# A change to a kernel

A Trainium2 kernel in raw Bass. Each change is traced through the code before it is run; then its result is given, and at the end why.

## The inputs

From the reference program:

~~~python
kernel_name = 'mk_hybrid_d2_jaxref_r8_187ce4'
~~~

The reference program's inputs, by name, type and shape:

~~~text
L0_attn_a_X: float32 [4, 512, 128]
L0_attn_a_Wq: float32 [128, 1024]
L0_attn_a_Wk: float32 [128, 256]
L0_attn_a_Wv: float32 [128, 256]
L0_attn_a_Wpost: float32 [1024, 128]
L0_attn_b_Wq: float32 [128, 256]
L0_attn_b_Wk: float32 [128, 256]
L0_attn_b_Wv: float32 [128, 128]
L0_attn_b_Wo: float32 [128, 128]
L0_attn_b_lambda_q1: float32 [8]
L0_attn_b_lambda_k1: float32 [8]
L0_attn_b_lambda_q2: float32 [8]
L0_attn_b_lambda_k2: float32 [8]
L0_attn_b_gamma: float32 [128]
L0_attn_b_beta: float32 [128]
L0_ffn_W_r: float32 [128, 128]
L0_ffn_W_k: float32 [128, 128]
L0_ffn_W_v: float32 [128, 128]
L0_ffn_mu_r: float32 [128]
L0_ffn_mu_k: float32 [128]
L1_attn_a_cpe1_w: float32 [128, 1, 3]
L1_attn_a_cpe1_b: float32 [128]
L1_attn_a_norm1_g: float32 [128]
L1_attn_a_norm1_b: float32 [128]
L1_attn_a_in_w: float32 [128, 128]
L1_attn_a_in_b: float32 [128]
L1_attn_a_actp_w: float32 [128, 128]
L1_attn_a_actp_b: float32 [128]
L1_attn_a_dwc_w: float32 [128, 1, 3]
L1_attn_a_dwc_b: float32 [128]
L1_attn_a_qk_w: float32 [128, 256]
L1_attn_a_qk_b: float32 [256]
L1_attn_a_lepe_w: float32 [128, 1, 3]
L1_attn_a_lepe_b: float32 [128]
L1_attn_a_out_w: float32 [128, 128]
L1_attn_a_out_b: float32 [128]
L1_attn_a_cpe2_w: float32 [128, 1, 3]
L1_attn_a_cpe2_b: float32 [128]
L1_attn_a_norm2_g: float32 [128]
L1_attn_a_norm2_b: float32 [128]
L1_attn_a_fc1_w: float32 [128, 512]
L1_attn_a_fc1_b: float32 [512]
L1_attn_a_fc2_w: float32 [512, 128]
L1_attn_a_fc2_b: float32 [128]
L1_attn_b_wq_w: float32 [128, 128]
L1_attn_b_wq_b: float32 [128]
L1_attn_b_wk_w: float32 [128, 128]
L1_attn_b_wk_b: float32 [128]
L1_attn_b_wv_w: float32 [128, 128]
L1_attn_b_wv_b: float32 [128]
L1_attn_b_wo_w: float32 [128, 128]
L1_attn_b_wo_b: float32 [128]
L1_ffn_w_router: float32 [128, 8]
L1_ffn_w_gating: float32 [128, 8]
L1_ffn_w_gate: float32 [8, 128, 512]
L1_ffn_w_up: float32 [8, 128, 512]
L1_ffn_w_down: float32 [8, 512, 128]
~~~

## The kernel

This version passes the check below. Parts that the changes do not touch are left out, as marked.

~~~python
from contextlib import ExitStack
import numpy as np
import concourse.bass as bass
from concourse import mybir
P = 128
C = 128
B = 4
T = 512
N = B * T
NT = N // P
TPC = T // P
HH = 4
D8 = 8
DA = 64
NE = 8
FF = 512
FB = FF // P
UNITS = HH * TPC
LEAD_A = 3
LEAD_N = 8
SPLIT8 = 3
ROWS8 = SPLIT8 * SPLIT8 * D8
SHIFT8 = 96
NSH = 2 * HH
EPS = 1e-5
F32 = mybir.dt.float32
BF16 = mybir.dt.bfloat16
ALU = mybir.AluOpType
ACT = mybir.ActivationFunctionType
AX = mybir.AxisListType
W_COLS = [
    ("a_wq", 1024), ("a_wk", 256), ("a_wv", 256), ("a_wpost", 1024),
    ("b_wq", 256), ("b_wk", 256), ("b_wv", 128), ("b_wo", 1024),
    ("c_wq", 128), ("c_wk", 128), ("c_wv", 128), ("c_wo", 512), ("c_vb", 128),
    ("f_wr", 128), ("f_wk", 128), ("f_wv", 128),
    ("m_in", 128), ("m_actp", 128), ("m_qk", 256), ("m_out", 128), ("m_fc1", 512), ("m_fc2", 512),
    ("e_route", 16), ("lam", 4 * D8),
]
K_COLS = [("ident", 128), ("mean", 128), ("rope", 128), ("ropeT", 128), ("block", 128), ("pick", 6)]
V_COLS = [
    "f_mur", "f_muk", "c_qb", "c_kb", "c_ob", "b_gamma", "b_beta",
    "cpe1_w0", "cpe1_w1", "cpe1_w2", "cpe1_b", "n1_g", "n1_b", "in_b", "actp_b",
    "dwc_w0", "dwc_w1", "dwc_w2", "dwc_b", "q_b", "k_b", "lepe_w0", "lepe_w1", "lepe_w2", "lepe_b",
    "out_b", "cpe2_w0", "cpe2_w1", "cpe2_w2", "cpe2_b", "n2_g", "n2_b",
    "fc1_b0", "fc1_b1", "fc1_b2", "fc1_b3", "fc2_b", "odd", "zero", "eps", "tiny",
]
LAMBDA_INIT = 0.8 - 0.6 * float(np.exp(-0.3 * 11))
def offsets(cols):
    at, out = 0, {}
    for name, n in cols:
        out[name] = (at, n)
        at += n
    return out, at
def few(g, n):
    return isinstance(g, int) and g < n
def run_groups(eng, ng, body, head=2, tail=2):
    loops = (ng - head - tail) // 3
    for g in range(head):
        body(g, g % 3, g // 3)
    with eng.Fori(0, loops) as t:
        for q in range(head, head + 3):
            body(3 * t + q, q % 3, t + q // 3)
    for g in range(3 * loops + head, ng):
        body(g, g % 3, g // 3)
def build(nc, x_in, wts, cst, vec, moe_w, stack_const, ident_bf, out):
    wofs, wn = offsets(W_COLS)
    kofs, kn = offsets(K_COLS)
    with ExitStack() as ctx:
        def sb(name, shape, dt=F32):
            return ctx.enter_context(nc.sbuf_tensor(name, shape, dt))
        sems = {}
        def sem(name):
            if name not in sems:
                sems[name] = ctx.enter_context(nc.semaphore(name))
            return sems[name]
        def dram(name, shape, dt):
            return nc.dram_tensor(name, shape, dt, kind="Internal").ap()
# ... lines 78 to 88 left out
        std = sb("std", [P, N])
# ... lines 90 to 98 left out
        osum = sq[:, 0:2 * T].rearrange("p (s t) -> p s t", s=2)
        osum3 = sq[:, 0:3 * T].rearrange("p (s t) -> p s t", s=3)
        n_inv = std[:, 2 * T:3 * T]
        onorm = std[:, 0:2 * T].rearrange("p (s t) -> p s t", s=2)
        maskrow = sq[:, N // 2:N].bitcast(BF16)
        mx = sb("mx", [P, UNITS])
# ... lines 105 to 109 left out
        ps = ctx.enter_context(nc.psum_tensor("ps", [P, 8, T], F32))
        def w(name, a=0, n=None):
            o, full = wofs[name]
            return wsb[:, o + a:o + a + (full - a if n is None else n)]
        def k(name):
            o, n = kofs[name]
            return ksb[:, o:o + n]
        def v(name):
            i = V_COLS.index(name)
            return vsb[:, i:i + 1]
        def ch(t, c):
            return t[:, c * T:(c + 1) * T]
        def bf_view(at, n):
            return arena[:, at:at + n // 2].bitcast(BF16)
# ... lines 124 to 148 left out
        def link(dve, ins):
            dchain[0] += 1
            ins.then_inc(sem("dve_chain"), 1)
            dve.wait_ge(sem("dve_chain"), dchain[0])
        def stage_end(eng, s):
            eng.drain().then_inc(sem("stage_done"), 1)
            eng.wait_ge(sem("stage_done"), 5 * s)
# ... lines 156 to 173 left out
        def ln_act(act, i, dst):
            for c in range(B):
                act.wait_ge(sem("ln_cent"), B * i + c + 1)
                nc.scalar.activation(ch(sq, c), ch(dst, c), ACT.Square).then_inc(sem("ln_sq"), 1)
            for c in range(B):
                act.wait_ge(sem("ln_var"), B * i + c + 1)
                nc.scalar.activation(dev[:, TPC * c:TPC * (c + 1)], bankB[c][:, 0:TPC], ACT.Sqrt, bias=v("eps")) \
                    .then_inc(sem("ln_std"), 1)
# ... lines 182 to 196 left out
        def conv_dve(dve, dst, src, c, center, left, right, bias):
            d, s = ch(dst, c), ch(src, c)
            link(dve, nc.vector.tensor_scalar(d, s, v(center), v(bias), ALU.mult, ALU.add))
            link(dve, nc.vector.scalar_tensor_tensor(d[:, 1:T], s[:, 0:T - 1], v(left), d[:, 1:T], ALU.mult, ALU.add))
            return nc.vector.scalar_tensor_tensor(d[:, 0:T - 1], s[:, 1:T], v(right), d[:, 0:T - 1],
                                                  ALU.mult, ALU.add)
        x_tok = sq[:, :].rearrange("p (t c) -> p t c", t=NT)
        def load_sp(sp):
            sp.dma_start(x_tok, x_in.rearrange("b (t p) c -> p (b t) c", p=P)).then_inc(sem("x_loaded"), 16)
            sp.dma_start(ksb[:, :], cst).then_inc(sem("const_loaded"), 16)
            sp.dma_start(vsb[:, :], vec).then_inc(sem("const_loaded"), 16)
            sp.dma_start(identb[:, :], ident_bf).then_inc(sem("const_loaded"), 16)
            sp.dma_start(wsb[:, :], wts).then_inc(sem("weights_loaded"), 16)
            sp.dma_start(moe[:, :, :, :], moe_w).then_inc(sem("moe_loaded"), 16)
            sp.wait_ge(sem("x_loaded"), 16)
            sp.wait_ge(sem("const_loaded"), 48)
        def load_pe(pe):
            pe.wait_ge(sem("x_loaded"), 16)
            pe.wait_ge(sem("const_loaded"), 48)
            for t in range(NT):
                nc.tensor.transpose(ps[:, t // TPC, (t % TPC) * P:(t % TPC + 1) * P], x_tok[:, t, :],
                                    k("ident")).then_inc(sem("x_turned"), 1)
        def load_act(act):
            for c in range(B):
                act.wait_ge(sem("x_turned"), TPC * (c + 1))
                nc.scalar.activation(ch(x, c), bankA[c], ACT.Copy).then_inc(sem("x_set"), 1)
        NQA, NKA = 8, 2
        NPA = NQA + NKA
        def aproj_pe(pe):
            ln_pe(pe, 0, x)
            pe.wait_ge(sem("weights_loaded"), 16)
            for b in range(B):
                pe.wait_ge(sem("ln_out"), b + 1)
                for j in range(NPA):
# ... lines 231 to 233 left out
                    if n >= 8:
                        pe.wait_ge(sem("a_lo"), n - 7)
                    lhs = w("a_wq", j * P, P) if j < NQA else w("a_wk", (j - NQA) * P, P)
                    nc.tensor.matmul(ps[:, n % 8, :], lhs, ch(xn, b), start=True, stop=True).then_inc(sem("a_proj"), 1)
            for t in range(NT):
                n = NPA * B + t
                if t < 8:
                    pe.wait_ge(sem("a_lo"), n - 7)
                else:
                    pe.wait_ge(sem("a_vset"), t - 7)
                nc.tensor.matmul(ps[:, n % 8, 0:HH * DA], xn[:, t * P:(t + 1) * P], w("a_wv"), start=True,
                                 stop=True).then_inc(sem("a_vproj"), 1)
        def aproj_act(act):
            ln_act(act, 0, xn)
            for n in range(NPA * B):
                act.wait_ge(sem("a_proj"), n + 1)
                if n >= 4:
                    act.wait_ge(sem(f"a_put{n % 4}"), 16 * (n // 4))
                    act.wait_ge(sem("a_lo"), n - 3)
                nc.scalar.activation(parts_out[:, n % 4, 0, :], ps[:, n % 8, :], ACT.Copy).then_inc(sem("a_hi"), 1)
            for t in range(NT):
                act.wait_ge(sem("a_vproj"), t + 1)
                nc.scalar.activation(v_wide[:, t, :], ps[:, (NPA * B + t) % 8, 0:HH * DA],
                                     ACT.Copy).then_inc(sem("a_vset"), 1)
        def aproj_dve(dve):
            ln_dve(dve, 0, x, xn)
            for n in range(NPA * B):
                dve.wait_ge(sem("a_hi"), n + 1)
                if n >= 4:
                    dve.wait_ge(sem(f"pool_put{n % 4}"), 16 * (n // 4))
                nc.vector.tensor_tensor(parts_out[:, n % 4, 1, :], ps[:, n % 8, :], parts_out[:, n % 4, 0, :],
                                        ALU.subtract).then_inc(sem("a_lo"), 1)
        def a_store(eng, part, ready, put):
            for n in range(NPA * B):
                b, j = n // NPA, n % NPA
                eng.wait_ge(sem(ready), n + 1)
                if j < NQA:
                    dst = a_q[HH * b + j // 2, part, :, 2 * (j % 2):2 * (j % 2) + 2, :].rearrange("d h t -> h d t")
                else:
                    g = HH * b + 2 * (j - NQA)
                    dst = a_k[g:g + 2, part, :, :]
                eng.dma_start(dst, parts_out[:, n % 4, part, :]).then_inc(sem(f"{put}{n % 4}"), 16)
        def aproj_sp(sp):
            a_store(sp, 0, "a_hi", "a_put")
            for t in range(NT):
                sp.wait_ge(sem("a_vset"), t + 1)
                b, i = t // TPC, t % TPC
                sp.dma_start(a_v[HH * b:HH * b + HH, :, i, :].rearrange("g p d -> p g d"),
                             v_wide[:, t, :].rearrange("p (g d) -> p g d", g=HH)).then_inc(sem("a_vput"), 16)
            for i in range(4):
                sp.wait_ge(sem(f"a_put{i}"), 16 * NPA * B // 4)
            sp.wait_ge(sem("a_vput"), 16 * NT)
        def aproj_pool(pool):
            for c in range(B):
                pool.wait_ge(sem("ln_out"), c + 1)
                nc.gpsimd.tensor_tensor(ch(x, c), ch(x, c), ch(xn, c), ALU.add).then_inc(sem("x_plus_n"), 1)
            a_store(pool, 1, "a_lo", "pool_put")
            for i in range(4):
                pool.wait_ge(sem(f"pool_put{i}"), 16 * NPA * B // 4)
        NGA = 16
        def aload(sp, g, m):
            s = sem(f"a_got{m}")
            sp.dma_start(st_a[m], a_q[bass.ds(g, 1), 0].rearrange("g d h t -> g d (h t)").broadcast_to([2, DA, HH * T])).then_inc(s, 16)
            sp.dma_start(st_b[m][0:DA], a_q[bass.ds(g, 1), 1].rearrange("g d h t -> (g d) h t")).then_inc(s, 16)
            sp.dma_start(ka[m], a_k[bass.ds(g, 1)].rearrange("g a d t -> (g a d) t")).then_inc(s, 16)
            sp.dma_start(st_c[m][0:DA], a_k[bass.ds(g, 1), 0].rearrange("g d t -> d g t")
                         .broadcast_to([DA, HH, T])).then_inc(s, 16)
            sp.dma_start(va[m][:, :, DA:2 * DA], a_v[bass.ds(g, 1)].rearrange("g p k d -> (g p) k d")).then_inc(s, 16)
        def a_sp(sp):
# ... lines 303 to 306 left out
            aload(sp, 1, 1)
            def body(g, m, o):
                if isinstance(g, int) and g + 2 >= NGA:
                    return
                if not (isinstance(g, int) and g == 0):
                    sp.wait_ge(sem("a_av"), UNITS * g)
                aload(sp, g + 2, (m + 2) % 3)
            run_groups(sp, NGA, body)
            sp.wait_ge(sem("a_sel"), 48)
        def a_pe(pe):
            def pass1(m, u, slot):
                h, i = u // TPC, u % TPC
                q = slice(i * P, (i + 1) * P)
                nc.tensor.matmul(score[slot], st_a[m][:, h, q], ka[m], start=True, stop=False)
                nc.tensor.matmul(score[slot], st_b[m][0:DA, h, q], st_c[m][0:DA, h, :], start=False,
                                 stop=True).then_inc(sem("a_s"), 1)
            def values(g, m, u, first):
                h, i = u // TPC, u % TPC
                pe.wait_ge(sem("a_exp"), UNITS * g + u + 1)
                if i == 0 and not (first and h < 2):
                    pe.wait_ge(sem("a_oset"), HH * g + h - 1)
                o = DA if h % 2 == 0 else 0
                nc.tensor.matmul(o_bank[h % 2], va[m][:, i, o:o + P], pbuf[:, u % 4, :], start=(i == 0),
                                 stop=(i == TPC - 1)).then_inc(sem("a_av"), 1)
            def turn_sums(g, pair):
                pe.wait_ge(sem("a_oset"), HH * g + 2 * pair + 2)
                for i in range(TPC):
                    for j in range(2):
                        last = nc.tensor.matmul(sh_bank[:, 2 * i + j:2 * i + j + 1], osum[:, j, i * P:(i + 1) * P],
                                                k("pick")[:, HH + j:HH + j + 1], start=True, stop=True)
                last.then_inc(sem("a_sums"), 1)
            def spread(g, pair):
                pe.wait_ge(sem("a_rec"), 2 * g + pair + 1)
                for i in range(TPC):
                    for j in range(2):
                        last = nc.tensor.matmul(sh_bank[DA * j:DA * j + DA, i * P:(i + 1) * P],
                                                rsum[:, 2 * i + j:2 * i + j + 1].broadcast_to([P, DA]), k("ident"),
                                                start=True, stop=True)
                last.then_inc(sem("a_spread"), 1)
            def project(g, m, pair, first):
                if pair == 0:
                    pe.wait_ge(sem("a_wset"), g + 1)
                    if not first:
                        pe.wait_ge(sem("a_add"), g)
                pe.wait_ge(sem("a_norm"), HH * g + 2 * pair + 2)
                nc.tensor.matmul(pr_bank, wog[:, m, pair * P:(pair + 1) * P], onorm[:, pair, :],
                                 start=(pair == 0), stop=(pair == 1)).then_inc(sem("a_pr"), 1)
            def turn_shift(g):
                pe.wait_ge(sem("a_shift"), g + 1)
                for i in range(TPC):
                    last = nc.tensor.matmul(sh_bank[0:NSH, i * P:(i + 1) * P], shift[:, i, :, :], identb[:, :],
                                            start=True, stop=True)
                last.then_inc(sem("a_turn"), 1)
            pe.wait_ge(sem("a_got0"), 80)
            for u in range(UNITS + LEAD_A):
# ... lines 362 to 366 left out
                pass1(u // UNITS, u % UNITS, u % 2)
            def body(g, m, o):
                first = isinstance(g, int) and g == 0
                if first:
                    pe.wait_ge(sem("a_sel"), 48)
                    pe.wait_ge(sem("a_ones"), 1)
                for u in range(UNITS):
                    h, i = u // TPC, u % TPC
                    ahead, u1 = 1 + (u + LEAD_A) // UNITS, (u + LEAD_A) % UNITS
                    if not (isinstance(g, int) and g + ahead >= NGA):
                        if u1 == 0:
                            pe.wait_ge(sem(f"a_got{(m + 2) % 3}"), 80 * (o + (m + 2) // 3 + 1))
                        pe.wait_ge(sem("a_max"), UNITS * (g + ahead) + u1 - 1)
                        pass1((m + ahead) % 3, u1, u1 % 2)
                    if i == 0:
                        pe.wait_ge(sem("a_shset"), HH * g + h + 1)
                    if not (first and u < 2):
                        pe.wait_ge(sem("a_exp"), UNITS * g + u - 1)
                    q = slice(i * P, (i + 1) * P)
                    nc.tensor.matmul(tscore[u % 2], ka[m][:, q], st_a[m][:, h, :], start=True, stop=False)
                    nc.tensor.matmul(tscore[u % 2], st_c[m][0:DA + NSH, h, q], st_b[m][0:DA + NSH, h, :],
                                     start=False, stop=True).then_inc(sem("a_t"), 1)
                    if u >= 1:
                        values(g, m, u - 1, first)
                    elif not first:
                        values(g - 1, (m + 2) % 3, UNITS - 1, False)
                    if not first and u == 3:
                        pe.wait_ge(sem("a_shset"), HH * g + HH)
                        turn_sums(g - 1, 1)
                    if not first and u == 5:
                        spread(g - 1, 1)
                    if not first and u == 7:
                        project(g - 1, (m + 2) % 3, 1, first)
                    if u == 11:
                        if first:
                            pe.wait_ge(sem("a_shset"), HH)
                        turn_sums(g, 0)
                    if u == 13:
                        spread(g, 0)
                    if u == 15:
                        project(g, m, 0, first)
                        if not (isinstance(g, int) and g == NGA - 1):
                            turn_shift(g + 1)
# ... lines 410 to 414 left out
        def a_act(act):
            def shifts(g, m):
                act.wait_ge(sem("a_turn"), g + 1)
                for h in range(HH):
                    nc.scalar.activation(st_b[m][DA:DA + NSH, h, :], sh_bank[0:NSH, :], ACT.Copy) \
                        .then_inc(sem("a_shset"), 1)
            shifts(0, 0)
            def copy_out(g, h, first):
                act.wait_ge(sem("a_av"), UNITS * g + TPC * h + TPC)
                if not (first and h < 2):
                    act.wait_ge(sem("a_norm"), HH * g + h - 1)
                nc.scalar.activation(osum[:, h % 2, :], o_bank[h % 2], ACT.Copy).then_inc(sem("a_oset"), 1)
            def body(g, m, o):
                first = isinstance(g, int) and g == 0
                for u in range(UNITS):
                    act.wait_ge(sem("a_t"), UNITS * g + u + 1)
                    if not (first and u < 4):
                        act.wait_ge(sem("a_av"), UNITS * g + u - 3)
                    nc.scalar.activation(pbuf[:, u % 4, :], tscore[u % 2], ACT.Exp, scale=DA ** -0.5) \
                        .then_inc(sem("a_exp"), 1)
                    if u == 1 and not first:
                        copy_out(g - 1, 3, False)
                    if u == 7:
                        copy_out(g, 0, first)
                    if u == 9:
                        copy_out(g, 1, first)
                    if u == 14:
                        copy_out(g, 2, first)
                if not (isinstance(g, int) and g == NGA - 1):
                    shifts(g + 1, (m + 1) % 3)
            run_groups(act, NGA, body)
            copy_out(NGA - 1, 3, False)
        def a_dve(dve):
            def row_max(n, u):
                dve.wait_ge(sem("a_s"), n)
                h, i = u // TPC, u % TPC
                nc.vector.reduce_max(mx[:, i * HH + h:i * HH + h + 1], score[u % 2], AX.X).then_inc(sem("a_max"), 1)
            def negate(n, g):
                dve.wait_ge(sem("a_max"), n)
                m3 = mx[:, :].rearrange("p (i h) -> p i h", i=TPC)
                nc.vector.tensor_scalar(shift[:, :, 0, :], m3, -1.0, None, ALU.mult).then_inc(sem("a_shift_hi"), 1)
                dve.wait_ge(sem("a_shift_hi"), g + 1)
                nc.vector.scalar_tensor_tensor(shift[:, :, 1, :], m3, -1.0, shift[:, :, 0, :], ALU.mult,
                                               ALU.subtract).then_inc(sem("a_shift"), 1)
                dve.wait_ge(sem("a_shift"), g + 1)
            def add(g):
                dve.wait_ge(sem("a_pr"), 2 * g + 2)
                at = (g // HH) * T
                nc.vector.tensor_tensor(x[:, bass.ds(at, T)], x[:, bass.ds(at, T)], pr_bank, ALU.add) \
                    .then_inc(sem("a_add"), 1)
            def recip(g, pair):
                dve.wait_ge(sem("a_sums"), 2 * g + pair + 1)
                nc.vector.reciprocal(rsum[:, 0:2 * TPC], sh_bank[:, 0:2 * TPC]).then_inc(sem("a_rec"), 1)
            def norm(g, pair, first):
                dve.wait_ge(sem("a_spread"), 2 * g + pair + 1)
                if not first:
                    dve.wait_ge(sem("a_pr"), 2 * g + pair - 1)
                for j in range(2):
                    r = slice(DA * j, DA * j + DA)
                    nc.vector.tensor_tensor(onorm[r, pair, :], osum[r, j, :], sh_bank[r, :], ALU.mult) \
                        .then_inc(sem("a_norm"), 1)
            for u in range(UNITS + LEAD_A):
                if u == UNITS:
                    negate(UNITS, 0)
                row_max(u + 1, u % UNITS)
            def body(g, m, o):
                first = isinstance(g, int) and g == 0
                for u in range(UNITS):
                    ahead, u1 = 1 + (u + LEAD_A) // UNITS, (u + LEAD_A) % UNITS
                    if not (isinstance(g, int) and g + ahead >= NGA):
                        row_max(UNITS * (g + ahead) + u1 + 1, u1)
                        if u1 == UNITS - 1:
                            negate(UNITS * (g + 2), g + 1)
                    if not first and u == 4:
                        recip(g - 1, 1)
                    if not first and u == 6:
                        norm(g - 1, 1, isinstance(g, int) and g == 1)
                    if not first and u == 8:
                        add(g - 1)
                    if u == 12:
                        recip(g, 0)
                    if u == 14:
                        norm(g, 0, first)
            run_groups(dve, NGA, body)
            recip(NGA - 1, 1)
            norm(NGA - 1, 1, False)
            add(NGA - 1)
        def a_pool(pool):
            for m in range(3):
                nc.gpsimd.memset(va[m][:, :, 0:DA], 1.0)
                last = nc.gpsimd.memset(va[m][:, :, 2 * DA:3 * DA], 1.0)
            last.then_inc(sem("a_ones"), 1)
            def body(g, m, o):
                if not (isinstance(g, int) and g < 3):
                    pool.wait_ge(sem("a_pr"), 2 * g - 4)
                kv = g % HH
                nc.gpsimd.tensor_copy(wog[:, m, :], wsb[:, bass.ds(kv * (2 * P) + wofs["a_wpost"][0], 2 * P)]) \
                    .then_inc(sem("a_wset"), 1)
            run_groups(pool, NGA, body, 3, 0)
        class Narrow:
            def __init__(self, n, ln, tensors, groups_per_batch, heads, bias, masked, before):
                self.n, self.ln, self.tensors, self.gpb = n, ln, tensors, groups_per_batch
                self.heads, self.bias, self.masked = heads, bias, masked
                self.ng = B * groups_per_batch
                self.before = before
                self.pool_base = 4 * NPA * B if before is None else before.pool_base + 4 * before.np
                self.np = 2 * tensors * B
            def s(self, name):
                return sem(f"n_{name}")
            def base(self, name):
                if self.before is None:
                    return 0
                e = self.before
                if name[:3] == "got":
                    return 96 * len(range(int(name[3]), e.ng, 3))
                if name[:3] == "put":
                    return 32 * (e.np // 4)
                once = {"mask": 1, "maskput": 16, "rows": 96, "ones": 1, "vproj": NT, "vset": NT}
                if name in once:
                    return once[name]
                if name in ("proj", "full", "rest", "mid", "hi", "lo"):
                    return e.np
                return e.ng * {"s": UNITS, "max": UNITS, "t": UNITS, "exp": UNITS, "shset": HH, "av": TPC,
                               "gath": 16, "recput": 16, "recgot": 16}.get(name, 1)
            def proj(self, idx):
                b, j = idx // (2 * self.tensors), idx % (2 * self.tensors)
                kind, tj = ("q", j) if j < self.tensors else ("k", j - self.tensors)
                return b, kind, tj
            def proj_pe(self, pe):
# ... lines 544 to 560 left out
                def middle(idx):
                    act.wait_ge(self.s("rest"), self.base("rest") + idx + 1)
                    nc.scalar.activation(parts_out[:, idx % 4, 1, :], ch(pb[1], idx % 4), ACT.Copy) \
                        .then_inc(self.s("mid"), 1)
# ... lines 565 to 574 left out
            def proj_dve(self, dve):
# ... lines 576 to 586 left out
                for t in range(NT):
                    dve.wait_ge(self.s("vproj"), self.base("vproj") + t + 1)
                    src = ps[:, 6 + t % 2, 0:C]
                    if self.n == "c":
                        nc.vector.tensor_tensor(v_narrow[:, t, :], src, w("c_vb"), ALU.add).then_inc(self.s("vset"), 1)
                    else:
                        nc.vector.tensor_copy(v_narrow[:, t, :], src).then_inc(self.s("vset"), 1)
                if self.masked:
                    dve.wait_ge(sem("ln_out"), B * self.ln + B)
                    nc.vector.tensor_scalar(maskrow[0:1, :], xn[0:1, :], 0.0, -3e38, ALU.is_equal, ALU.mult) \
                        .then_inc(self.s("mask"), 1)
                else:
                    nc.vector.memset(maskrow[0:1, :], 0.0).then_inc(self.s("mask"), 1)
                    lam = w("lam").rearrange("p (a d) -> p a d", a=4)
# ... lines 601 to 612 left out
            def proj_sp(self, sp):
                for idx in range(self.np):
                    b, kind, tj = self.proj(idx)
                    dst = n_q if kind == "q" else n_k
                    g = self.gpb * b + HH * tj
                    for part, ready in ((0, "hi"), (1, "mid")):
# ... lines 619 to 632 left out
            def proj_pool(self, pool):
                for m in range(3):
                    last = nc.gpsimd.memset(vn[m][:, :, :, :], 1.0)
                if not self.masked:
                    for c in range(B):
                        last = nc.gpsimd.memset(ch(acc_narrow, c), 0.0)
                last.then_inc(self.s("ones"), 1)
                for idx in range(self.np):
                    pool.wait_ge(self.s("mid"), self.base("mid") + idx + 1)
                    pool.wait_ge(sem(f"pool_put{idx % 4}"), self.pool_base + 16 * (idx // 4))
                    nc.gpsimd.tensor_tensor(parts_out[:, idx % 4, 2, :], ch(pb[1], idx % 4), parts_out[:, idx % 4, 1, :],
                                            ALU.subtract).then_inc(self.s("lo"), 1)
                    b, kind, tj = self.proj(idx)
                    dst = n_q if kind == "q" else n_k
                    g = self.gpb * b + HH * tj
                    pool.wait_ge(self.s("lo"), self.base("lo") + idx + 1)
# ... lines 649 to 665 left out
            def invert(self, sp, g, m):
                sp.wait_ge(self.s("oset"), self.base("oset") + g + 1)
                sp.dma_start(rsum, osum3[D8:P:32, m, :]) \
                    .then_inc(self.s("gath"), 16)
                sp.wait_ge(self.s("rec"), self.base("rec") + g + 1)
                sp.dma_start(n_rec.rearrange("j (c k) -> (j c) k", k=UNITS), rsum).then_inc(self.s("recput"), 16)
                sp.wait_ge(self.s("recput"), self.base("recput") + 16 * (g + 1))
                sp.dma_start(n_inv, n_rec.unsqueeze(1).broadcast_to([HH, P // HH, T])).then_inc(self.s("recgot"), 16)
            def main_sp(self, sp):
                self.load(sp, 0, 0)
                self.load(sp, 1, 1)
                def body(g, m, o):
                    if not (isinstance(g, int) and g + 2 >= self.ng):
                        if not few(g, 1):
                            sp.wait_ge(self.s("t"), self.base("t") + UNITS * g)
                        self.load(sp, g + 2, (m + 2) % 3)
                    if not few(g, 1):
                        self.invert(sp, g - 1, (m + 2) % 3)
                run_groups(sp, self.ng, body)
                self.invert(sp, self.ng - 1, (self.ng - 1) % 3)
            def main_pe(self, pe):
                def pass1(m, u):
                    i, h = u // HH, u % HH
                    nc.tensor.matmul(n_score[(m + u) % 3], st_a[m][0:ROWS8 + 2, h, i * P:(i + 1) * P],
                                     st_c[m][0:ROWS8 + 2, h, :], start=True, stop=True).then_inc(self.s("s"), 1)
                def values(g, m, i, first):
                    pe.wait_ge(self.s("exp"), self.base("exp") + UNITS * g + HH * (i + 1))
                    if i == 0:
                        pe.wait_ge(self.s("vst"), self.base("vst") + g + 1)
                        if not first:
                            pe.wait_ge(self.s("oset"), self.base("oset") + g)
                    for h in range(HH):
                        last = nc.tensor.matmul(n_o[32 * h:32 * h + 32, :], vn[m][:, i, h, :],
                                                pbuf[:, HH * (i % 2) + h, :], start=(i == 0), stop=(i == TPC - 1))
                    last.then_inc(self.s("av"), 1)
                def project(g, m):
                    pe.wait_ge(self.s("norm"), self.base("norm") + g + 1)
                    nc.tensor.matmul(n_x, wog[:, m, 0:P], onorm[:, 0, :], start=True, stop=True) \
                        .then_inc(self.s("pr"), 1)
                def turn_shift(g):
                    pe.wait_ge(self.s("shift"), self.base("shift") + g + 1)
                    for i in range(TPC):
                        last = nc.tensor.matmul(n_x[0:NSH, i * P:(i + 1) * P], shift[:, i, :, :], identb[:, :],
                                                start=True, stop=True)
                    last.then_inc(self.s("turn"), 1)
                pe.wait_ge(self.s("got0"), self.base("got0") + 96)
                for u in range(UNITS + LEAD_N):
                    if u >= 3:
                        pe.wait_ge(self.s("max"), self.base("max") + u - 2)
                    if u == UNITS:
                        turn_shift(0)
                        pe.wait_ge(self.s("got1"), self.base("got1") + 96)
                    pass1(u // UNITS, u % UNITS)
                def body(g, m, o):
                    first = isinstance(g, int) and g == 0
                    for u in range(UNITS):
                        i, h = u // HH, u % HH
                        ahead, u1 = 1 + (u + LEAD_N) // UNITS, (u + LEAD_N) % UNITS
                        if not (isinstance(g, int) and g + ahead >= self.ng):
                            if u1 == 0:
                                got = f"got{(m + 2) % 3}"
                                pe.wait_ge(self.s(got), self.base(got) + 96 * (o + (m + 2) // 3 + 1))
                            pe.wait_ge(self.s("max"), self.base("max") + UNITS * (g + ahead) + u1 - 2)
                            pass1((m + ahead) % 3, u1)
                        if i == 0:
                            pe.wait_ge(self.s("shset"), self.base("shset") + HH * g + h + 1)
                        if not (first and u < 3):
                            pe.wait_ge(self.s("exp"), self.base("exp") + UNITS * g + u - 2)
                        nc.tensor.matmul(n_tscore[(m + u) % 3], st_c[m][0:SHIFT8 + NSH, h, i * P:(i + 1) * P],
                                         st_a[m][0:SHIFT8 + NSH, h, :], start=True, stop=True).then_inc(self.s("t"), 1)
                        if u == 1 and not first:
                            values(g - 1, (m + 2) % 3, TPC - 1, False)
                        if h == 2 and i >= 1:
                            values(g, m, i - 1, first)
                        if u == 5 and not few(g, 2):
                            project(g - 2, (m + 1) % 3)
                        if u == 10 and not (isinstance(g, int) and g == self.ng - 1):
                            if not few(g, 2):
                                pe.wait_ge(self.s("add"), self.base("add") + g - 1)
                            turn_shift(g + 1)
                run_groups(pe, self.ng, body, 3)
                n = self.ng
                values(n - 1, (n - 1) % 3, TPC - 1, False)
                project(n - 2, (n - 2) % 3)
                pe.wait_ge(self.s("add"), self.base("add") + n - 1)
                project(n - 1, (n - 1) % 3)
            def main_act(self, act):
                def shift_row(g, m, h):
                    act.wait_ge(self.s("turn"), self.base("turn") + g + 1)
                    nc.scalar.activation(st_a[m][SHIFT8:SHIFT8 + NSH, h, :], n_x[0:NSH, :], ACT.Copy) \
                        .then_inc(self.s("shset"), 1)
                for h in range(HH):
                    shift_row(0, 0, h)
                def copy_out(g, m):
                    act.wait_ge(self.s("av"), self.base("av") + TPC * g + TPC)
                    if not few(g, 3):
                        act.wait_ge(self.s("norm"), self.base("norm") + g - 2)
                    nc.scalar.activation(osum3[:, m, :], n_o, ACT.Copy).then_inc(self.s("oset"), 1)
                def body(g, m, o):
                    first = isinstance(g, int) and g == 0
                    for u in range(UNITS):
                        act.wait_ge(self.s("t"), self.base("t") + UNITS * g + u + 1)
                        if u % HH == 0 and not (first and u < 2 * HH):
                            act.wait_ge(self.s("av"), self.base("av") + TPC * g + u // HH - 1)
                        nc.scalar.activation(pbuf[:, u % 8, :], n_tscore[(m + u) % 3], ACT.Exp, scale=D8 ** -0.5) \
                            .then_inc(self.s("exp"), 1)
                        if u == 3 and not first:
                            copy_out(g - 1, (m + 2) % 3)
                        if u in (11, 12) and not (isinstance(g, int) and g == self.ng - 1):
                            for h in (0, 1) if u == 11 else (2, 3):
                                shift_row(g + 1, (m + 1) % 3, h)
                run_groups(act, self.ng, body, 4)
                copy_out(self.ng - 1, (self.ng - 1) % 3)
            def main_dve(self, dve):
                def row_max(n, m, u):
                    dve.wait_ge(self.s("s"), self.base("s") + n)
                    nc.vector.reduce_max(mx[:, u:u + 1], n_score[(m + u) % 3], AX.X).then_inc(self.s("max"), 1)
                def negate(n, g):
                    dve.wait_ge(self.s("max"), self.base("max") + n)
                    m3 = mx[:, :].rearrange("p (i h) -> p i h", i=TPC)
                    nc.vector.tensor_scalar(shift[:, :, 0, :], m3, -1.0, None, ALU.mult).then_inc(self.s("shift_hi"), 1)
                    dve.wait_ge(self.s("shift_hi"), self.base("shift_hi") + g + 1)
                    nc.vector.scalar_tensor_tensor(shift[:, :, 1, :], m3, -1.0, shift[:, :, 0, :], ALU.mult,
                                                   ALU.subtract).then_inc(self.s("shift"), 1)
                    dve.wait_ge(self.s("shift"), self.base("shift") + g + 1)
                def recip(g):
                    dve.wait_ge(self.s("gath"), self.base("gath") + 16 * (g + 1))
                    nc.vector.reciprocal(rsum, rsum).then_inc(self.s("rec"), 1)
                def norm(g, m, first):
                    dve.wait_ge(self.s("recgot"), self.base("recgot") + 16 * (g + 1))
                    if not first:
                        dve.wait_ge(self.s("pr"), self.base("pr") + g)
                    nc.vector.tensor_tensor(onorm[:, 0, :], osum3[:, m, :], n_inv, ALU.mult) \
                        .then_inc(self.s("norm"), 1)
                def add(g):
                    dve.wait_ge(self.s("pr"), self.base("pr") + g + 1)
                    at = (g // self.gpb) * T
                    dst = x if self.masked else acc_narrow
                    nc.vector.tensor_tensor(dst[:, bass.ds(at, T)], dst[:, bass.ds(at, T)], n_x, ALU.add) \
                        .then_inc(self.s("add"), 1)
                for u in range(UNITS + LEAD_N):
                    if u == UNITS:
                        negate(UNITS, 0)
                    row_max(u + 1, u // UNITS, u % UNITS)
                def body(g, m, o):
                    first = isinstance(g, int) and g == 0
                    for u in range(UNITS):
                        ahead, u1 = 1 + (u + LEAD_N) // UNITS, (u + LEAD_N) % UNITS
                        if not (isinstance(g, int) and g + ahead >= self.ng):
                            row_max(UNITS * (g + ahead) + u1 + 1, (m + ahead) % 3, u1)
                            if u1 == UNITS - 1:
                                negate(UNITS * (g + 2), g + 1)
                        if u == 3 and not few(g, 2):
                            norm(g - 2, (m + 1) % 3, isinstance(g, int) and g == 2)
                        if u == 7 and not few(g, 2):
                            add(g - 2)
                        if u == 8 and not first:
                            recip(g - 1)
                run_groups(dve, self.ng, body, 3)
                n = self.ng
                norm(n - 2, (n - 2) % 3, False)
                add(n - 2)
                recip(n - 1)
                norm(n - 1, (n - 1) % 3, False)
                add(n - 1)
            def main_pool(self, pool):
                def body(g, m, o):
                    b = g // self.gpb
                    gb = g % self.gpb
                    if not (isinstance(g, int) and g < 3):
                        pool.wait_ge(self.s("pr"), self.base("pr") + g - 2)
                    vt = ub[0]
                    if self.masked:
                        src = vt[:, bass.ds(b * T + gb * (HH * D8), (TPC - 1) * C + HH * D8)]
                        for i in range(TPC):
                            nc.gpsimd.tensor_copy(vn[m][:, i, :, 0:D8],
                                                  src[:, i * C:i * C + HH * D8].rearrange("p (h d) -> p h d", h=HH))
                    else:
                        src = vt[:, bass.ds(b * T + gb * (2 * D8), (TPC - 1) * C + 2 * D8)]
                        for i in range(TPC):
                            for s2 in range(2):
                                nc.gpsimd.tensor_copy(
                                    vn[m][:, i, :, 0:D8].rearrange("p (h s) d -> p h s d", s=2)[:, :, s2, :],
                                    src[:, i * C:i * C + 2 * D8].rearrange("p (h d) -> p h d", h=2))
                    nc.gpsimd.tensor_copy(wog[:, m, 0:P], wsb[:, bass.ds(gb * P + wofs[f"{self.n}_wo"][0], P)]) \
                        .then_inc(self.s("vst"), 1)
                run_groups(pool, self.ng, body, 3, 0)
        att_b = Narrow("b", 2, 2, 8, 2, {"q": "zero", "k": "zero"}, False, None)
        att_c = Narrow("c", 9, 1, 4, 4, {"q": "c_qb", "k": "c_kb"}, True, att_b)
        def bnorm_dve(dve):
            ln_dve(dve, 3, acc_narrow, pb[0], "b_gamma", "b_beta")
            for c in range(B):
                dve.wait_ge(sem("ln_out"), B * 3 + c + 1)
                nc.vector.tensor_tensor(ch(x, c), ch(x, c), ch(pb[0], c), ALU.add).then_inc(sem("bnorm_add"), 1)
        def mix_pe(pe, r, i):
            ln_pe(pe, i, x)
            for c in range(B):
                pe.wait_ge(sem("mix_r_in"), B * r + c + 1)
                nc.tensor.matmul(bankA[c], w("f_wr"), ch(tmp[0], c), start=True, stop=True).then_inc(sem("mix_r"), 1)
                pe.wait_ge(sem("mix_k_in"), B * r + c + 1)
                nc.tensor.matmul(bankB[c], w("f_wk"), ch(tmp[1], c), start=True, stop=True).then_inc(sem("mix_k"), 1)
            for c in range(B):
                pe.wait_ge(sem("mix_sq"), B * r + c + 1)
                nc.tensor.matmul(bankB[c], w("f_wv"), ch(tmp[3], c), start=True, stop=True).then_inc(sem("mix_v"), 1)
        def mix_act(act, r, i):
            ln_act(act, i, xn)
            for c in range(B):
                act.wait_ge(sem("mix_r"), B * r + c + 1)
                nc.scalar.activation(ch(tmp[2], c), bankA[c], ACT.Sigmoid).then_inc(sem("mix_sig"), 1)
                act.wait_ge(sem("mix_k"), B * r + c + 1)
                nc.scalar.activation(ch(tmp[3], c), bankB[c], ACT.Relu).then_inc(sem("mix_relu"), 1)
                act.wait_ge(sem("mix_relu"), B * r + c + 1)
                nc.scalar.activation(ch(tmp[3], c), ch(tmp[3], c), ACT.Square).then_inc(sem("mix_sq"), 1)
        def mix_dve(dve, r, i):
            ln_dve(dve, i, x, xn)
            for j, mu in enumerate(("f_mur", "f_muk")):
                link(dve, nc.vector.tensor_scalar(small[:, 24 + j:25 + j], v(mu), -1.0, 1.0, ALU.mult, ALU.add))
            for c in range(B):
                dve.wait_ge(sem("ln_out"), B * i + c + 1)
                for j, (mu, name) in enumerate((("f_mur", "mix_r_in"), ("f_muk", "mix_k_in"))):
# ... lines 886 to 895 left out
        EQ, EK = ub
        KF = pb[0]
        TOK = pb[1]
        KT = [parts_out[:, 2 * j:2 * j + 2, :, :].rearrange("p a b t -> p (a b t)").bitcast(F32)[:, 0:T]
              for j in range(2)]
        mats = osum[:, 0, :]
        kvs = osum[:, 1, :]
        rkv = onorm[:, 0, :]
        def sub(t, c):
            return t[:, c * P:(c + 1) * P]
# ... lines 906 to 946 left out
            def fc2(n):
                c, f = n // FB, n % FB
                pe.wait_ge(sem("l_gelu"), n + 1)
                nc.tensor.matmul(bankB[c], w("m_fc2", f * P, P), pbuf[:, n % 8, :], start=(f == 0),
                                 stop=(f == FB - 1)).then_inc(sem("l_fc2"), 1)
# ... lines 952 to 1060 left out
        NU = NE * FB
        def moe_pe(pe, r, i):
# ... lines 1063 to 1070 left out
            with pe.Fori(0, B) as c:
                cc = c + B * r
                def weights(e):
                    if e == 0:
                        pe.wait_ge(sem("e_cwc"), cc + 1)
                    else:
                        pe.wait_ge(sem("e_xs"), cc * NE + e)
                    for j in range(TPC):
                        last = nc.tensor.matmul(w_bank[:, j * P:(j + 1) * P],
                                                cwc[:, j * NE + e:j * NE + e + 1].broadcast_to([P, P]), k("ident"),
                                                start=True, stop=True)
                    last.then_inc(sem("e_w"), 1)
                def down(n):
                    e, f = n // FB, n % FB
                    pe.wait_ge(sem("e_hid"), cc * NU + n + 1)
                    nc.tensor.matmul(y_bank, moe[:, 2, e, f * P:(f + 1) * P], hid[n % 4], start=(n == 0),
                                     stop=(n == NU - 1)).then_inc(sem("e_down"), 1)
# ... lines 1088 to 1137 left out
                def scaled(e):
                    dve.wait_ge(sem("e_w"), cc * NE + e + 1)
                    nc.vector.tensor_tensor(xs[e % 2], xn[:, at], w_bank, ALU.mult).then_inc(sem("e_xs"), 1)
# ... lines 1141 to 1153 left out
        def out_pe(pe):
            for t in range(NT):
                nc.tensor.transpose(ps[:, t // TPC, (t % TPC) * P:(t % TPC + 1) * P], x[:, t * P:(t + 1) * P],
                                    k("ident")).then_inc(sem("y_turned"), 1)
        def out_act(act):
            for c in range(B):
                act.wait_ge(sem("y_turned"), TPC * (c + 1))
                nc.scalar.activation(ch(sq, c), bankA[c], ACT.Copy).then_inc(sem("y_set"), 1)
        def out_sp(sp):
            for c in range(B):
                sp.wait_ge(sem("y_set"), c + 1)
                sp.dma_start(out[c].rearrange("(t p) c -> p t c", p=P),
                             ch(sq, c).rearrange("p (t c) -> p t c", t=TPC)).then_inc(sem("y_out"), 16)
            sp.wait_ge(sem("y_out"), 16 * B)
# ... lines 1168 to 1243 left out
        def _(dve):
# ... lines 1245 to 1266 left out
            for c in range(B):
                dve.wait_ge(att_c.s("add"), att_c.base("add") + att_c.ng)
                nc.vector.tensor_scalar(ch(x, c), ch(x, c), v("c_ob"), None, ALU.add).then_inc(sem("c_bias"), 1)
            stage_end(dve, 12)
# ... lines 1271 to 1322 left out
def kernel(**inputs):
# ... lines 1324 to 1328 left out
    def narrow(wt, tensors):
        return wt.reshape(C, tensors, 4, HH, D8).transpose(0, 1, 2, 4, 3).reshape(C, -1)
    def narrow_vec(b):
        return b.reshape(4, HH, D8).transpose(0, 2, 1).reshape(-1)
    def out_rows(wt, groups, per_head):
        o = np.zeros((P, groups, C), np.float32)
        for g in range(groups):
            for j in range(HH):
                hd = (HH * g + j) // per_head
                o[32 * j:32 * j + D8, g] = wt[hd * D8:(hd + 1) * D8]
        return o.reshape(P, -1)
# ... lines 1340 to 1379 left out
    aps = [nc.dram_tensor(n, t.shape, mybir.dt.from_np(t.dtype), kind="ExternalInput").ap() for n, t in arrays.items()]
    out = nc.dram_tensor("out", (B, T, C), F32, kind="ExternalOutput").ap()
# ... lines 1382 to 1385 left out
~~~

## The check

Each version is built for the chip and then run in the instruction-level simulator with its race detector on. The run must end, and the outputs must be finite and agree with the reference within bounds. A version can fail by a data race, a semaphore race, a deadlock, NaN or inf, wrong values, a read of memory that it has not written, or a refusal by the build. The simulator fills memory that was never written with NaN and refuses most reads of bytes that still belong to an earlier tile.

## Change 1, to the kernel above

~~~diff
--- before.py
+++ after.py
@@ -18,6 +18,7 @@
 UNITS = HH * TPC
 LEAD_A = 3
 LEAD_N = 8
+RECIP_AT, PROJECT_AT, ADD_AT, TURN_AT = 9, 7, 10, 12
 SPLIT8 = 3
 ROWS8 = SPLIT8 * SPLIT8 * D8
 SHIFT8 = 96
@@ -737,18 +738,18 @@
                             values(g - 1, (m + 2) % 3, TPC - 1, False)
                         if h == 2 and i >= 1:
                             values(g, m, i - 1, first)
-                        if u == 5 and not few(g, 2):
+                        if u == PROJECT_AT and not few(g, 2):
                             project(g - 2, (m + 1) % 3)
-                        if u == 10 and not (isinstance(g, int) and g == self.ng - 1):
+                        if u == TURN_AT and not (isinstance(g, int) and g == self.ng - 1):
                             if not few(g, 2):
                                 pe.wait_ge(self.s("add"), self.base("add") + g - 1)
                             turn_shift(g + 1)
                 run_groups(pe, self.ng, body, 3)
                 n = self.ng
                 values(n - 1, (n - 1) % 3, TPC - 1, False)
-                project(n - 2, (n - 2) % 3)
-                pe.wait_ge(self.s("add"), self.base("add") + n - 1)
-                project(n - 1, (n - 1) % 3)
+                for g in (n - 2, n - 1):
+                    pe.wait_ge(self.s("add"), self.base("add") + g)
+                    project(g, g % 3)
             def main_act(self, act):
                 def shift_row(g, m, h):
                     act.wait_ge(self.s("turn"), self.base("turn") + g + 1)
@@ -771,8 +772,8 @@
                             .then_inc(self.s("exp"), 1)
                         if u == 3 and not first:
                             copy_out(g - 1, (m + 2) % 3)
-                        if u in (11, 12) and not (isinstance(g, int) and g == self.ng - 1):
-                            for h in (0, 1) if u == 11 else (2, 3):
+                        if u in (TURN_AT + 1, TURN_AT + 2) and not (isinstance(g, int) and g == self.ng - 1):
+                            for h in (0, 1) if u == TURN_AT + 1 else (2, 3):
                                 shift_row(g + 1, (m + 1) % 3, h)
                 run_groups(act, self.ng, body, 4)
                 copy_out(self.ng - 1, (self.ng - 1) % 3)
@@ -789,14 +790,10 @@
                                                    ALU.subtract).then_inc(self.s("shift"), 1)
                     dve.wait_ge(self.s("shift"), self.base("shift") + g + 1)
                 def recip(g):
+                    if not few(g, 1):
+                        dve.wait_ge(self.s("norm"), self.base("norm") + g)
                     dve.wait_ge(self.s("gath"), self.base("gath") + 16 * (g + 1))
                     nc.vector.reciprocal(rsum, rsum).then_inc(self.s("rec"), 1)
-                def norm(g, m, first):
-                    dve.wait_ge(self.s("recgot"), self.base("recgot") + 16 * (g + 1))
-                    if not first:
-                        dve.wait_ge(self.s("pr"), self.base("pr") + g)
-                    nc.vector.tensor_tensor(onorm[:, 0, :], osum3[:, m, :], n_inv, ALU.mult) \
-                        .then_inc(self.s("norm"), 1)
                 def add(g):
                     dve.wait_ge(self.s("pr"), self.base("pr") + g + 1)
                     at = (g // self.gpb) * T
@@ -815,25 +812,24 @@
                             row_max(UNITS * (g + ahead) + u1 + 1, (m + ahead) % 3, u1)
                             if u1 == UNITS - 1:
                                 negate(UNITS * (g + 2), g + 1)
-                        if u == 3 and not few(g, 2):
-                            norm(g - 2, (m + 1) % 3, isinstance(g, int) and g == 2)
-                        if u == 7 and not few(g, 2):
+                        if u == RECIP_AT and not first:
+                            recip(g - 1)
+                        if u == ADD_AT and not few(g, 2):
                             add(g - 2)
-                        if u == 8 and not first:
-                            recip(g - 1)
                 run_groups(dve, self.ng, body, 3)
-                n = self.ng
-                norm(n - 2, (n - 2) % 3, False)
-                add(n - 2)
-                recip(n - 1)
-                norm(n - 1, (n - 1) % 3, False)
-                add(n - 1)
+                add(self.ng - 2)
+                recip(self.ng - 1)
+                add(self.ng - 1)
             def main_pool(self, pool):
-                def body(g, m, o):
+                def norm(g, m, first):
+                    pool.wait_ge(self.s("recgot"), self.base("recgot") + 16 * (g + 1))
+                    if not first:
+                        pool.wait_ge(self.s("pr"), self.base("pr") + g)
+                    nc.gpsimd.tensor_tensor(onorm[:, 0, :], osum3[:, m, :], n_inv, ALU.mult) \
+                        .then_inc(self.s("norm"), 1)
+                def operands(g, m):
                     b = g // self.gpb
                     gb = g % self.gpb
-                    if not (isinstance(g, int) and g < 3):
-                        pool.wait_ge(self.s("pr"), self.base("pr") + g - 2)
                     vt = ub[0]
                     if self.masked:
                         src = vt[:, bass.ds(b * T + gb * (HH * D8), (TPC - 1) * C + HH * D8)]
@@ -849,7 +845,17 @@
                                     src[:, i * C:i * C + 2 * D8].rearrange("p (h d) -> p h d", h=2))
                     nc.gpsimd.tensor_copy(wog[:, m, 0:P], wsb[:, bass.ds(gb * P + wofs[f"{self.n}_wo"][0], P)]) \
                         .then_inc(self.s("vst"), 1)
-                run_groups(pool, self.ng, body, 3, 0)
+                operands(0, 0)
+                def body(g, m, o):
+                    if not few(g, 2):
+                        norm(g - 2, (m + 1) % 3, few(g, 3))
+                    if not (isinstance(g, int) and g == self.ng - 1):
+                        if not few(g, 2):
+                            pool.wait_ge(self.s("pr"), self.base("pr") + g - 1)
+                        operands(g + 1, (m + 1) % 3)
+                run_groups(pool, self.ng, body, 3)
+                for g in (self.ng - 2, self.ng - 1):
+                    norm(g, g % 3, False)
         att_b = Narrow("b", 2, 2, 8, 2, {"q": "zero", "k": "zero"}, False, None)
         att_c = Narrow("c", 9, 1, 4, 4, {"q": "c_qb", "k": "c_kb"}, True, att_b)
         def bnorm_dve(dve):
~~~

### Trace

1. The hunks, in the diff's order.
 - Constants: RECIP_AT 9, PROJECT_AT 7, ADD_AT 10, TURN_AT 12.
 - `main_pe`: project moves from u=5 to 7 and turn_shift from 10 to 12 (bank `n_x`). The epilogue puts an `add` wait before both projects.
 - `main_act`: shift_row moves from u=11,12 to 13,14 (`st_a`, reading `n_x`).
 - `main_dve`: `norm` leaves. `recip` gains a `norm` wait and moves from u=8 to 9; add moves from u=7 to 10.
 - `main_pool`: `norm` arrives (`onorm`, `osum3`, `n_inv`). The operand copies (`vn`, `wog`) run one group ahead, and run_groups is now (3, 2).

2. Operand legality. The new `nc.gpsimd.tensor_tensor` reads `osum3` (a view of `sq`) and `n_inv` (a view of `std`), and writes `onorm` (also `std`). All three are SBUF. The Trainium skill's PSUM page bars GpSimd from PSUM only, so the operands' memory space is legal. `n_inv` is columns 2T..3T and `onorm` 0..2T, so input and output are disjoint.

3. Trip counts on Pool. att_b has ng=32: loops=(32-5)//3=9, symbolic g 3..29, tail 30 and 31. att_c has ng=16: loops=3, symbolic 3..11, tail 12..15. `operands(0, 0)` comes first; g=0 gives operands(1,1) and g=1 gives operands(2,2). g=2 runs norm(0,0,first), then waits pr>=1 and runs operands(3,0). g=31 skips operands, so vst totals 32. Norms run 0..29 in the body and 30, 31 in the epilogue, 32 in all, so `base("norm")` for att_c stays right. The largest symbolic operand index is 30: b=3, gb at most 7, and 1536+112+400=2048 columns fits. In att_c index 12 gives b=3, and 1536+96+416=2048 also fits.

4. Are `vn` and `wog` overwritten too soon? operands(g+1) uses slot (g+1)%3, last held by group g-2. The wait is `pr` >= g-1, meaning project(g-2) is complete. That project follows values(g-2,3) on PE, and the tensor engine page says matmuls complete in program order. Both old readers are finished. At g=2 the wait is pr>=1 and slot 0 belonged to group 0.

5. Is `onorm` overwritten before its project reads it? norm(g) waits pr>=g, so projects 0..g-1 are done. Only norm(0) omits it; g=3 runs norm(1) with pr>=1. The reader waits norm>=g+1. This is ordered both ways.

6. Removing norm from DVE removed an implicit order: norm(g-1) used to precede recip(g) on one queue, and recip's `rec` releases the DMA that rewrites `n_inv`. Can that DMA now overtake Pool's read? recip(g) now has `dve.wait_ge(self.s("norm"), self.base("norm") + g)`. Thus `rec`=g+1 implies norms 0..g-1 complete, and invert waits for rec before both later DMAs. recip(0) skips the wait with nothing earlier in this stage; recip(1) waits norm>=1. The same chain shows recgot(g-1) landed before recput(g) rewrites `n_rec`, since norm(g-1) waited for `recgot` 16*g. So only one recgot DMA is in flight and the multiples of 16 cannot be mixed.

7. `osum3` reuse: copy_out(g) waits norm>=g-2, that is norm(g-3), the previous user of slot g%3. For norm's read, oset is waited on by SP before the chain ending in recgot, so ACT's write is ordered ahead of Pool.

8. `n_x` has three users. In body g, project(g-2) at u=7 follows PE's waits shset>=4g+1..4g+4 at u=0..3, so ACT has finished shift_row(g). add(g-2) reads after pr>=g-1. turn_shift(g+1) at u=12 waits add>=g-1, so DVE's read is complete. shift_row(g+1) waits turn>=g+2. The next project, in body g+1, again waits for shset. No PSUM overlap appears here.

9. Does the epilogue have the same order? Body g=n-1 runs no turn_shift, so nothing there waits for add(n-3). Formerly DVE's norm(n-2), after add(n-3), supplied that. Now `pe.wait_ge(self.s("add"), self.base("add") + g)` with g=n-2 means adds 0..n-3 are done before project(n-2). For g=n-1 it means add(n-2). With n=32 the values are add>=30 and 31. The accumulator's successive adds are ordered through the same add-to-PE-to-pr chain.

10. Steady-state deadlock test, body g.
 - PE u=7 needs norm(g-2). That needs recgot for g-2, and so recip(g-2) in DVE body g-1 at u=9, and pr>=g-2 from body g-1. All are earlier.
 - DVE u=9, recip(g-1), needs norm(g-2), just shown, and gath(g-1). That needs copy_out(g-1) at ACT u=3, which needs values(g-1,3) at PE u=1 and norm(g-4).
 - PE reaches u=1 without gath(g-1) or copy_out(g-1), and norm(g-4) is earlier. While DVE stands at u=9, PE can stop on `max` near u=11, which gath does not need.
 - DVE u=10 add needs PE u=7. PE u=12 needs that add, and DVE's row_max up to u=10 needs only pass1 through PE u=10.
 - negate for g+1 is at DVE u=7, before turn_shift at PE u=12.

11. ACT and vst. shift_row at ACT u=13 follows t for u=13; PE issues that after turn_shift at u=12. PE u=15 needs exp through u=12 only, and body g+1 waits for shset later. values(g,0) at PE u=6 needs vst>=g+1 from operands(g) in Pool body g-1, whose pr>=g-2 comes from PE body g-1 u=7. No cycle.

12. Final trips, n=32. DVE add(30) waits pr>=31. PE project(30) waits add>=30 and norm>=31; Pool norm(30) needs recgot 31*16 and pr>=30, both reached in body 31. DVE recip(31) then waits norm>=31 and gath(31). SP's last invert feeds Pool norm(31), which also needs pr>=31. project(31) waits add>=31 and norm>=32, and add(31) ends. The chain advances.

13. `shift` reuse with turn_shift later: negate for g+1 in DVE body g follows row_max for pass1 at PE u=7, which follows turn_shift(g) in body g-1. In-order matmul completion closes it.

14. `load` and the stage assembly are partly left out; the diff does not alter them. No printed line yields a fault. The riskiest new access is Pool's read of `n_inv` against SP's next DMA, closed by recip's new `norm` wait; next is project(n-2) on `n_x`, closed by the epilogue's `add` wait. The forecast is that the version passes.

Verdict before the run: it passes the check (chance of passing: 90 in 100).

### Result

The version passed the check.

## Why change 1 passed

A near version failed with a data race:

~~~text
RaceCondition: Single-core race (core 0)
WRITE(std) without proper synchronization with prior op READ(std) which is Pool instruction #418, but this WRITE is only synchronized with Pool instructions through #417. The current op is SDMA packets on HWDGE queue of SP (qSPDynamicHW) engines 0,1,2,3 (#465 on engine 0).
Prior Instruction I-1307 :  PL TensorTensor wait:S[n_pr]>=28 out=[dt.float32@std_set:[[2048, 128], [1, 512]]] in=[dt.float32@sq_set+512:[[2048, 128], [1, 512]], dt.float32@std_set+1024:[[2048, 128], [1, 512]]] op=AluOpType.mult  update:S[n_norm]++1
[cut]
~~~

From that version to this one:

~~~diff
--- before.py
+++ after.py
@@ -748,7 +748,7 @@
                 n = self.ng
                 values(n - 1, (n - 1) % 3, TPC - 1, False)
-                project(n - 2, (n - 2) % 3)
-                pe.wait_ge(self.s("add"), self.base("add") + n - 1)
-                project(n - 1, (n - 1) % 3)
+                for g in (n - 2, n - 1):
+                    pe.wait_ge(self.s("add"), self.base("add") + g)
+                    project(g, g % 3)
             def main_act(self, act):
                 def shift_row(g, m, h):
@@ -791,4 +791,6 @@
                     dve.wait_ge(self.s("shift"), self.base("shift") + g + 1)
                 def recip(g):
+                    if not few(g, 1):
+                        dve.wait_ge(self.s("norm"), self.base("norm") + g)
                     dve.wait_ge(self.s("gath"), self.base("gath") + 16 * (g + 1))
                     nc.vector.reciprocal(rsum, rsum).then_inc(self.s("rec"), 1)
~~~

The weakest point is `n_inv`: Pool's norm reads it while SP's next `invert` overwrites it by DMA. Before the change, `norm` and `recip` shared DVE's queue, with norm(g-1) ahead of recip(g). Now recip's `dve.wait_ge(self.s("norm"), self.base("norm") + g)` holds back `rec`, and SP waits for `rec` before both later DMAs.

The near version lacks that wait. Its message names Pool's multiply under `n_pr>=28`, so norm(28), against an SP DMA writing `std`. The write is likely the `n_inv` load of group 29: its source's slowest dimension is `HH` = 4, which by the DMA page's rule gives four engines, as reported.

The group fits the code. Mid-loop, the row_max at u=8 and 9 waits on PE's pass1, issued after project(g-2) at u=7 has waited for norm(g-2). In body 30, `g + ahead >= self.ng` removes pass1 from u=8 on, so recip(29) could run before norm(28) finished.

The other hunk orders project(30) after add(29) on `n_x`. Without it norm(30) needs nothing of DVE later than recip(30), at u=9, before add(29) at u=10. That second race is likely but not run. The deciding rule, that a write must be synchronized with the other engine's earlier read, directly or through other engines as here, comes from the message and code.

On a chip. No chip run of this version is shown, and a pass in the simulator leaves that open.

The trace in hindsight. The forecast was right. Step 6 decided it: it found the order lost with DVE's norm and the recip wait that replaces it; step 9 closed the epilogue's `n_x` order. One false step: step 10, "PE can stop on `max` near u=11". With DVE held at recip, u=9, row_max has brought the count to 16(g+2)+2. PE's need at u=11 is 16(g+2)+1 and at u=12 it is 16(g+2)+2, both met; the first `max` stall would be u=13, and PE stops earlier, at u=12, on the `add` wait before turn_shift. The no-cycle finding stands. The simulator pass settles the checker's doubt over `n_inv` and `n_x`. Step 14 left `load` and the stage assembly open because their lines are not all printed.

To carry over. When an operation moves to another engine, list what its old queue position ordered, here the next reciprocal and the DMA it releases, and check for an explicit completion wait, especially in the last groups where prefetch waits drop out.
